# Filler matmuls on TensorE during the opening phases, paced by waits on the image-load, statistics and Vector step semaphores

A Trainium2 kernel in raw Bass, reviewed for correctness before it was run.

## The reference

~~~python
import numpy as np
import jax
import jax.numpy as jnp
def _softmax(x, axis=-1):
    return jax.nn.softmax(x, axis=axis)
def _gelu(x):
    return jax.nn.gelu(x, approximate=True)
def _silu(x):
    return jax.nn.silu(x)
def _sigmoid(x):
    return jax.nn.sigmoid(x)
def _layernorm(x, axis=-1, eps=1e-05):
    m = jnp.mean(x, axis=axis, keepdims=True)
    v = jnp.var(x, axis=axis, keepdims=True)
    return (x - m) / jnp.sqrt(v + eps)
def _scatter_add(tgt, idx, src, axis=0):
    return tgt.at[idx].add(src)
def _segment_sum(src, seg, n):
    return jax.ops.segment_sum(src, seg, n)
kernel_name = 'mk_vit_tower_postln_d1_tok_img256_r4_62a9c7'
def setup_inputs(seed: int=0):
    np.random.seed(seed)
    _w = jnp.asarray
    def _rec_inputs():
        import jax
        import jax.numpy as jnp
        _rk = jax.random.key(seed)
        x = -0.00040386 + 0.999972 * jax.random.normal(jax.random.fold_in(_rk, 1), (4, 3, 224, 224), jnp.float32)
        return x
    x = _rec_inputs()
    def _L0_tok_setup():
        import jax, jax.numpy as jnp
        import numpy as np
        EPS = 1e-05
        P = 8
        DIM = 64
        NUM_TOKENS = 64
        PATCH_DIM = 3 * P * P
        def layernorm(x, g, b):
            mu = jnp.mean(x, axis=-1, keepdims=True)
            var = jnp.mean(jnp.square(x - mu), axis=-1, keepdims=True)
            return (x - mu) * jax.lax.rsqrt(var + EPS) * g + b
        key = jax.random.key(seed)
        ks = jax.random.split(key, 8)
        b, c, h, w = (16, 3, 128, 128)
        x = jax.random.normal(ks[0], (b, c, h, w), dtype=jnp.float32)
        ln1_g = jnp.ones((PATCH_DIM,), jnp.float32)
        ln1_b = jnp.zeros((PATCH_DIM,), jnp.float32)
        W1 = jax.random.normal(ks[1], (PATCH_DIM, DIM), jnp.float32) * 0.02
        b1 = jnp.zeros((DIM,), jnp.float32)
        ln2_g = jnp.ones((DIM,), jnp.float32)
        ln2_b = jnp.zeros((DIM,), jnp.float32)
        Wp1 = jax.random.normal(ks[2], (DIM, DIM), jnp.float32) * 0.02
        bp1 = jnp.zeros((DIM,), jnp.float32)
        lnp_g = jnp.ones((DIM,), jnp.float32)
        lnp_b = jnp.zeros((DIM,), jnp.float32)
        Wp2 = jax.random.normal(ks[3], (DIM, NUM_TOKENS), jnp.float32) * 0.02
        bp2 = jnp.zeros((NUM_TOKENS,), jnp.float32)
        return {'x': x, 'ln1_g': ln1_g, 'ln1_b': ln1_b, 'W1': W1, 'b1': b1, 'ln2_g': ln2_g, 'ln2_b': ln2_b, 'Wp1': Wp1, 'bp1': bp1, 'lnp_g': lnp_g, 'lnp_b': lnp_b, 'Wp2': Wp2, 'bp2': bp2}
    _L0_tok_all = _L0_tok_setup()
    _L0_tok_in = {k: v for k, v in _L0_tok_all.items() if k in ('ln1_g', 'ln1_b', 'W1', 'b1', 'ln2_g', 'ln2_b', 'Wp1', 'bp1', 'lnp_g', 'lnp_b', 'Wp2', 'bp2')}
    del _L0_tok_all
    def _L0_attn_setup():
        import jax, jax.numpy as jnp
        import numpy as np
        TEMPERATURE = 1.0
        W_BLEND = 0.8
        EPS = 1e-12
        def _l2norm(x):
            n = jnp.sqrt(jnp.sum(x * x, axis=-1, keepdims=True))
            return x / jnp.maximum(n, EPS)
        key = jax.random.key(seed)
        feats = jax.random.normal(key, (4, 512, 64), dtype=jnp.float32)
        return {'feats': feats}
    _L0_attn_all = _L0_attn_setup()
    _L0_attn_in = {k: v for k, v in _L0_attn_all.items() if k in ()}
    del _L0_attn_all
    def _L0_ffn_setup():
        import math
        import jax, jax.numpy as jnp
        import numpy as np
        CAPACITY_FACTOR = 1.25
        key = jax.random.key(seed)
        ks = jax.random.split(key, 5)
        B, L, D, F, E = (8, 2048, 64, 256, 8)
        h = jax.random.normal(ks[0], (B, L, D), dtype=jnp.float32)
        gate_w = jax.random.normal(ks[1], (D, E), dtype=jnp.float32) * 0.02
        gate_b = jnp.zeros((E,), dtype=jnp.float32)
        w1 = jax.random.normal(ks[2], (E, D, F), dtype=jnp.float32) * (1.0 / math.sqrt(D))
        b1 = jnp.zeros((E, F), dtype=jnp.float32)
        w2 = jax.random.normal(ks[3], (E, F, D), dtype=jnp.float32) * (1.0 / math.sqrt(F))
        b2 = jnp.zeros((E, D), dtype=jnp.float32)
        return {'h': h, 'gate_w': gate_w, 'gate_b': gate_b, 'w1': w1, 'b1': b1, 'w2': w2, 'b2': b2}
    _L0_ffn_all = _L0_ffn_setup()
    _L0_ffn_in = {k: v for k, v in _L0_ffn_all.items() if k in ('gate_w', 'gate_b', 'w1', 'b1', 'w2', 'b2')}
    del _L0_ffn_all
    return {'x': x, 'L0_tok_ln1_g': _L0_tok_in['ln1_g'], 'L0_tok_ln1_b': _L0_tok_in['ln1_b'], 'L0_tok_W1': _L0_tok_in['W1'], 'L0_tok_b1': _L0_tok_in['b1'], 'L0_tok_ln2_g': _L0_tok_in['ln2_g'], 'L0_tok_ln2_b': _L0_tok_in['ln2_b'], 'L0_tok_Wp1': _L0_tok_in['Wp1'], 'L0_tok_bp1': _L0_tok_in['bp1'], 'L0_tok_lnp_g': _L0_tok_in['lnp_g'], 'L0_tok_lnp_b': _L0_tok_in['lnp_b'], 'L0_tok_Wp2': _L0_tok_in['Wp2'], 'L0_tok_bp2': _L0_tok_in['bp2'], 'L0_ffn_gate_w': _L0_ffn_in['gate_w'], 'L0_ffn_gate_b': _L0_ffn_in['gate_b'], 'L0_ffn_w1': _L0_ffn_in['w1'], 'L0_ffn_b1': _L0_ffn_in['b1'], 'L0_ffn_w2': _L0_ffn_in['w2'], 'L0_ffn_b2': _L0_ffn_in['b2']}
def reference(x, L0_tok_ln1_g, L0_tok_ln1_b, L0_tok_W1, L0_tok_b1, L0_tok_ln2_g, L0_tok_ln2_b, L0_tok_Wp1, L0_tok_bp1, L0_tok_lnp_g, L0_tok_lnp_b, L0_tok_Wp2, L0_tok_bp2, L0_ffn_gate_w, L0_ffn_gate_b, L0_ffn_w1, L0_ffn_b1, L0_ffn_w2, L0_ffn_b2):
    import jax
    import jax.numpy as jnp
    def _L0_tok_ref(x, ln1_g, ln1_b, W1, b1, ln2_g, ln2_b, Wp1, bp1, lnp_g, lnp_b, Wp2, bp2):
        import jax, jax.numpy as jnp
        import numpy as np
        EPS = 1e-05
        P = 8
        DIM = 64
        NUM_TOKENS = 64
        PATCH_DIM = 3 * P * P
        def layernorm(x, g, b):
            mu = jnp.mean(x, axis=-1, keepdims=True)
            var = jnp.mean(jnp.square(x - mu), axis=-1, keepdims=True)
            return (x - mu) * jax.lax.rsqrt(var + EPS) * g + b
        b, c, H, W = x.shape
        hp, wp = (H // P, W // P)
        patches = x.reshape(b, c, hp, P, wp, P)
        patches = jnp.transpose(patches, (0, 2, 4, 3, 5, 1))
        patches = patches.reshape(b, hp * wp, P * P * c)
        tokens = layernorm(patches, ln1_g, ln1_b)
        tokens = tokens @ W1 + b1
        tokens = layernorm(tokens, ln2_g, ln2_b)
        q = tokens
        k = tokens
        tokens = jnp.concatenate([q, k, tokens], axis=1)
        h1 = layernorm(tokens @ Wp1 + bp1, lnp_g, lnp_b)
        h1 = jax.nn.silu(h1)
        return h1 @ Wp2 + bp2
    def _L0_attn_ref(feats):
        import jax, jax.numpy as jnp
        import numpy as np
        TEMPERATURE = 1.0
        W_BLEND = 0.8
        EPS = 1e-12
        def _l2norm(x):
            n = jnp.sqrt(jnp.sum(x * x, axis=-1, keepdims=True))
            return x / jnp.maximum(n, EPS)
        B, N, C = feats.shape
        f = _l2norm(feats.reshape(B * N, C))
        scores = jnp.matmul(f, f.T) / TEMPERATURE
        attn = jax.nn.softmax(scores, axis=-1)
        feats_att = jnp.matmul(attn, f)
        feats_fcm = f * W_BLEND + feats_att * (1.0 - W_BLEND)
        return _l2norm(feats_fcm.reshape(B, N, C))
    def _L0_ffn_ref(h, gate_w, gate_b, w1, b1, w2, b2):
        import math
        import jax, jax.numpy as jnp
        import numpy as np
        CAPACITY_FACTOR = 1.25
        B, L, D = h.shape
        E = gate_w.shape[1]
        T = B * L
        C = max(1, math.ceil(CAPACITY_FACTOR * T / E))
        x = h.reshape(T, D)
        logits = x @ gate_w + gate_b
        probs = jax.nn.softmax(logits, axis=-1)
        idx = jnp.argmax(probs, axis=-1)
        prb = jnp.take_along_axis(probs, idx[:, None], axis=1)[:, 0]
        one_hot = jax.nn.one_hot(idx, E, dtype=jnp.float32)
        pos = (jnp.cumsum(one_hot, axis=0) * one_hot).sum(-1).astype(jnp.int32) - 1
        kept = pos < C
        pos_safe = jnp.where(kept, pos, C)
        buf = jnp.zeros((E, C, D), dtype=h.dtype).at[idx, pos_safe].set(x, mode='drop')
        hmid = jax.nn.relu(jnp.einsum('ecd,edf->ecf', buf, w1) + b1[:, None, :])
        ybuf = jnp.einsum('ecf,efd->ecd', hmid, w2) + b2[:, None, :]
        pos_g = jnp.minimum(pos, C - 1)
        y_tok = ybuf[idx, pos_g] * (prb * kept)[:, None]
        y = y_tok.reshape(B, L, D)
        y = jnp.nan_to_num(y, nan=0.0, posinf=10000.0, neginf=-10000.0)
        return y
    h = _L0_tok_ref(x, L0_tok_ln1_g, L0_tok_ln1_b, L0_tok_W1, L0_tok_b1, L0_tok_ln2_g, L0_tok_ln2_b, L0_tok_Wp1, L0_tok_bp1, L0_tok_lnp_g, L0_tok_lnp_b, L0_tok_Wp2, L0_tok_bp2)
    h = _layernorm(h + _L0_attn_ref(h), axis=-1)
    h = _layernorm(h + _L0_ffn_ref(h, L0_ffn_gate_w, L0_ffn_gate_b, L0_ffn_w1, L0_ffn_b1, L0_ffn_w2, L0_ffn_b2), axis=-1)
    return h
_drawn_inputs = setup_inputs
def setup_inputs(seed=0):
    import zlib
    import numpy as np
    out = dict(_drawn_inputs(seed))
    spreads = {'L0_tok_ln1_g': (1.0, 0.2),
     'L0_tok_ln1_b': (0.0, 0.1),
     'L0_tok_b1': (0.0, 0.1),
     'L0_tok_ln2_g': (1.0, 0.2),
     'L0_tok_ln2_b': (0.0, 0.1),
     'L0_tok_bp1': (0.0, 0.1),
     'L0_tok_lnp_g': (1.0, 0.2),
     'L0_tok_lnp_b': (0.0, 0.1),
     'L0_tok_bp2': (0.0, 0.1),
     'L0_ffn_gate_b': (0.0, 0.1),
     'L0_ffn_b1': (0.0, 0.8),
     'L0_ffn_b2': (0.0, 0.652)}
    factors = {}
    for name, (base, spread) in spreads.items():
        noise = np.random.default_rng([zlib.crc32(name.encode()), seed]).standard_normal(out[name].shape)
        drawn = base * np.exp(spread * noise) if base else spread * noise
        out[name] = jnp.asarray(drawn.astype(out[name].dtype))
    for name, factor in factors.items():
        out[name] = (out[name] * factor).astype(out[name].dtype)
    return out
~~~

## The kernel before

This version passed the check below.

Parts that the change does not touch are left out, as marked.

~~~python
from contextlib import ExitStack
import numpy as np
import concourse.bass as bass
from concourse import mybir
F32 = mybir.dt.float32
F16 = mybir.dt.float16
U32 = mybir.dt.uint32
I32 = mybir.dt.int32
ACT = mybir.ActivationFunctionType
ALU = mybir.AluOpType
AX = mybir.AxisListType
B, CH, IMG, PATCH = 4, 3, 224, 8
HP = IMG // PATCH
ROWS = B * HP
W = HP
D = 64
D2 = 2 * D
PD = CH * PATCH * PATCH
HALF = PD // 2
GW = 4
NB = W // GW
BLK = GW * ROWS
T = ROWS * W
COPIES = 3
E = 8
F = 256
FC = F // 128
CAP = -(-5 * COPIES * T // (4 * E))
KT_FULL = T // 128
KT_REST = T - KT_FULL * 128
KT = KT_FULL + 1
NPAIR = KT_FULL // 2 + 1
LAST = NPAIR - 1
PARTS = [slice(0, (NB - 3) * GW), slice((NB - 3) * GW, (NB - 1) * GW), slice((NB - 1) * GW, W)]
PAIRS = [slice(w, min(w + 2 * GW, W)) for w in range(0, W, 2 * GW)]
EPS = 1e-5
NORM_EPS = 1e-12
BIG = 3.4028234663852886e38
INF_AS = 10000.0
SPLIT = 256.0
WTOP = 8192.0
ACT_WP, DVE_LAST = (2, 3), 1
GROUPS = [range(4), range(4, NB)]
KEYS = [slice(0, 64), slice(64, 128)]
TR_BANK = [0, 2, 0, 2, 2, 2, 0]
SUM_BANK = [3, 2]
H_BANK = [(0, 1, 3)[g % 3] for g in range(NB)]
F_BANK = [0, 1, 0, 1, 2, 3, 0]
def layout():
    at, n = {}, 0
    for name, width in (("w1t", 2 * 2 * D), ("g1", 2), ("bl1", 2), ("b1", 1), ("wp1", D), ("g2", 1), ("bl2", ROWS),
                        ("bp1", D), ("centre", D2), ("ident", 128), ("pair", 2),
                        ("gp", 1), ("bp", 1), ("wp2", D2), ("bp2", D), ("stack", D), ("base", ROWS), ("image", ROWS),
                        ("ramp", E), ("gate_b", E), ("gate_w", E), ("eb1", E * FC), ("b2", E // 2)):
        at[name] = slice(n, n + width)
        n += width
    return at, n
AT, PACKED = layout()
EARLY = AT["pair"].stop
def pack(v):
    c = np.zeros((128, PACKED), np.float32)
    def put(name, a):
        c[:a.shape[0], AT[name]] = a.reshape(a.shape[0], -1)
    put("ident", np.eye(128))
    put("stack", np.tile(np.eye(D), (2, 1)))
    b, hp = np.divmod(np.arange(ROWS), HP)
    put("base", COPIES * (b[:, None] < b[None, :]) + (b[:, None] == b[None, :]) * (hp[:, None] < hp[None, :]))
    put("image", b[:, None] == b[None, :])
    put("ramp", np.tile(E - np.arange(E), (128, 1)))
# ... lines 70 to 74 left out
    def image_order(a):
        return a.reshape(PATCH * PATCH, CH, -1).transpose(1, 0, 2).reshape(2, HALF, -1).transpose(1, 0, 2)
    w = image_order(v["L0_tok_W1"])
    put("w1t", np.stack([w, w], 2))
# ... lines 79 to 85 left out
    put("bl2", np.tile(v["L0_tok_ln2_b"][:, None], (1, ROWS)))
    for name, key in (("bp1", "tok_bp1"), ("bp2", "tok_bp2"), ("gate_b", "ffn_gate_b")):
        put(name, np.tile(v["L0_" + key], (128, 1)))
# ... lines 89 to 99 left out
def vit_layer(nc, packed, select, x, w1, w2, out):
    with ExitStack() as ctx:
        def sb(name, shape, dt=F32):
            return ctx.enter_context(nc.sbuf_tensor(name, shape, dt))
        def sem(name):
            return ctx.enter_context(nc.semaphore(name))
        pk = sb("pk", [128, PACKED])
        def packed_at(name, n=128):
            return pk[0:n, AT[name]]
        ident = packed_at("ident")
        w1t = packed_at("w1t", HALF).rearrange("p (c k d) -> p c k d", c=2, k=2)
        sel = sb("sel", [E, E // 2 * D2], F16)
        img = sb("img", [ROWS, CH * PATCH, W, PATCH])
        xn = sb("xn", [ROWS, W, PD])
        xt = sb("xt", [HALF, 2, 2, BLK])
        stats = sb("stats", [ROWS, W, 6])
        ones_col = sb("ones_col", [128, 1])
        half_neg = sb("half_neg", [ROWS, W])
# ... lines 118 to 143 left out
        QH = sb("QH", [128, T], F16)
        QL = sb("QL", [128, T], F16)
        KHL = sb("KHL", [128, KT * 128], F16)
# ... lines 147 to 155 left out
        NE = 4
# ... lines 157 to 188 left out
        pre = sb("pre", [ROWS, E, W])
        rk = sb("rk", [ROWS, 3, E, W])
        rk_small = sb("rk_small", [ROWS, 4, E])
        kept = sb("kept", [ROWS, COPIES, W])
        rkw = sb("rkw", [ROWS, 3, W])
        o_all = xn[:].rearrange("p w f -> p (w f)").rearrange("p (c w d) -> p c w d", c=COPIES, d=D)
        pS = ctx.enter_context(nc.psum_tensor("pS", [128, 4, 512], F32))
        pR = ctx.enter_context(nc.psum_tensor("pR", [128, 4, 512], F32))
        pAV = pR[:, 0, 0:BLK]
        pY = [pR[:, 1 + i, 0:BLK] for i in range(2)]
        pM = pR[:, 3, :]
        pA = pM[0:ROWS, 0:GW * D].rearrange("p (w d) -> p w d", d=D)
        pDen = pM[0:ROWS, GW * D:GW * D + GW]
        pHot = pR[0:E, 0, 0:BLK]
        pLog = pM[0:ROWS, 0:GW * E].rearrange("p (w e) -> p w e", e=E)
        ld_img, ld_pack, ld_rest, ld_w1, ld_w2 = (sem(n) for n in ("ld_img", "ld_pack", "ld_rest", "ld_w1", "ld_w2"))
        zeroed = sem("zeroed")
        dv = sem("dv")
        dvp = sem("dvp")
        dvc = sem("dvc")
        dvf = sem("dvf")
        s_proot_in, s_proot = sem("s_proot_in"), sem("s_proot")
        s_froot_in, s_froot = sem("s_froot_in"), sem("s_froot")
        s_wts = sem("s_wts")
        s_wp2 = sem("s_wp2")
        s_bias = sem("s_bias")
        s_b1 = sem("s_b1")
        s_b1c = sem("s_b1c")
        s_biasc = sem("s_biasc")
        s_wmax_in, s_wmax = sem("s_wmax_in"), sem("s_wmax")
        s_wscale = sem("s_wscale")
        s_wcut = sem("s_wcut")
        s_ln1 = sem("s_ln1")
        s_xn = sem("s_xn")
        s_xa = sem("s_xa")
        s_tr = sem("s_tr")
        s_trc = sem("s_trc")
        s_mm = sem("s_mm")
        s_u = sem("s_u")
        s_ssq = sem("s_ssq")
        s_mm1 = sem("s_mm1")
        s_p = sem("s_p")
        s_sq = sem("s_sq")
        s_z = sem("s_z")
        s_zt = sem("s_zt")
        s_zc = sem("s_zc")
        s_sc = sem("s_sc")
        s_mm2 = sem("s_mm2")
        s_h = sem("s_h")
        s_hsq = sem("s_hsq")
        s_f = sem("s_f")
# ... lines 240 to 282 left out
        st_out = sem("st_out")
        ctx.enter_context(nc.allow_non_contiguous_dma(reason="a few hundred gains and biases, one to a partition"))
        block = ctx.enter_context(nc.Block())
        img_src = x.rearrange("b c (h q) w -> b h c (q w)", q=PATCH)
        def load_image(eng, b):
            for c in range(CH):
                dst = img[b * HP:(b + 1) * HP, c * PATCH:(c + 1) * PATCH].rearrange("p q w r -> p (q w r)")
                eng.dma_start(dst, img_src[b, :, c]).then_inc(ld_img, 16)
        def store(eng, n, c, b):
            w0, w1_ = PARTS[n].start, PARTS[n].stop
# ... lines 293 to 296 left out
        def _(sp):
            for b in (0, 1):
                load_image(sp, b)
            sp.wait_ge(ld_img, CH * B * 16)
            sp.dma_start(pk[:, EARLY:], packed[:, EARLY:]).then_inc(ld_rest, 16)
            for half in range(2):
                sp.dma_start(ew1[half * D:(half + 1) * D], w1.rearrange("e d f -> d e f")).then_inc(ld_w1, 16)
# ... lines 304 to 390 left out
        def _(act):
            act.dma_start(pk[:, 0:EARLY], packed[:, 0:EARLY]).then_inc(ld_pack, 16)
            for b in (2, 3):
                load_image(act, b)
            def copy_patches(g):
# ... lines 396 to 398 left out
                b = TR_BANK[g]
                nc.scalar.copy(xt[:, g % 2], pS[0:HALF, b:b + 2, 0:BLK]).then_inc(s_trc, 1)
            def copy_tokens(g):
                if g == 0:
# ... lines 403 to 412 left out
            def silu(g):
# ... lines 414 to 416 left out
                nc.scalar.activation(zc[:, g % 2], pS[:, 2 + g % 2, 0:2 * ROWS], ACT.Identity,
                                     bias=packed_at("bp"), scale=packed_at("gp")).then_inc(s_zc, 1)
                act.wait_ge(s_zc, 2 * g + 1)
                nc.scalar.activation(th[:, g % 2], zc[:, g % 2], ACT.Tanh, scale=0.5).then_inc(s_zc, 1)
            def square_h(g):
                act.wait_ge(s_h, g + 1)
                q = slice(g * GW, (g + 1) * GW)
                nc.scalar.square(tb[:, q], h_all[:, q]).then_inc(s_hsq, 1)
# ... lines 425 to 430 left out
            def copy_f(g):
                act.wait_ge(s_ft, g + 1)
                q = slice(g * BLK, (g + 1) * BLK)
                nc.scalar.copy(QH[:, q], pS[:, F_BANK[g], 0:BLK]).then_inc(s_ftc, 1)
                nc.scalar.copy(fT[:, q], pS[0:D, F_BANK[g], 0:BLK]).then_inc(s_ftc, 1)
            def copy_f2(k):
                act.wait_ge(s_f2, k + 1)
# ... lines 438 to 501 left out
            copy_f2(3)
            def exponentials(j, first, after_experts=True):
                for p in range(NPAIR):
                    act.wait_ge(s_S, add(j * NPAIR, p + 1))
# ... lines 506 to 510 left out
                    if p < LAST:
                        o, i = ex[:, p % NE], pS[:, 2 * (p % 2):2 * (p % 2) + 2, 0:BLK]
                    else:
                        o, i = ex[:, p % NE, 0], pS[:, 2 * (p % 2), 0:BLK]
                    nc.scalar.activation(o, i, ACT.Exp, scale=1.0 / (SPLIT * SPLIT)).then_inc(s_exp, 1)
                    if p == 1 and not first:
                        square_rows(2 * (j - 1), 1)
                    if p == 4 and not first:
                        square_rows(2 * (j - 1) + 1, 2)
                    if p == 7 and not first:
                        keep_h2(j - 1)
                    if p == 10 and not first:
                        copy_columns(j - 1, 0)
                act.wait_ge(s_av, add(j * NPAIR, NPAIR))
# ... lines 525 to 541 left out
            def copy_mask(j, p):
                act.wait_ge(s_mask, add(j * 4, p + 1))
                if not (isinstance(j, int) and j == 0):
                    act.wait_ge(s_part, add(j * 4, p - 1))
                nc.scalar.copy(msk[:, p], pAV).then_inc(s_mskc, 1)
# ... lines 547 to 549 left out
            def relus(j, slot=0, last_post=False):
                for p in range(4):
                    if p == 1:
                        act.wait_ge(s_es, NPAIR * NB if slot else add(j * NPAIR, 2 * NPAIR))
                    for i in range(4):
                        e, k = 2 * p + i % 2, i // 2
                        act.wait_ge(s_l1, add(j * E * FC, 4 * p + i + 1))
                        act.wait_ge(s_l2, add(j * 4, p + 1))
                        nc.scalar.activation(hm[p % 2][:, i], pS[:, i, 0:BLK], ACT.Relu,
                                             bias=eb1s[:, FC * e + k:FC * e + k + 1]).then_inc(s_relu, 1)
                        if p == 0 and i == 1:
                            gate_exp(j)
                    if p == 0:
                        act.wait_ge(s_turn, add(j, 1))
                        nc.scalar.copy(hotT[:], pHot).then_inc(s_hott, 1)
                    elif p < 3 or not last_post:
                        copy_mask(j, p - 1)
                    if last_post and p < 3:
                        keep_dropped(0, p)
                    if slot and p < 3:
                        keep_dropped(1, p)
                    if p == 2 and last_post:
                        copy_mask(j, p)
                    if p == 3:
# ... lines 574 to 576 left out
                if last_post:
                    copy_columns(NB - 1, 1)
            exponentials(0, True)
            exponentials(1, False, after_experts=False)
            act.wait_ge(s_wscale, 1)
            relus(0)
            with act.Fori(2, NB - 1) as j:
                exponentials(j, False)
                relus(j - 1)
            exponentials(NB - 1, False)
            relus(NB - 2, last_post=True)
            relus(NB - 1, slot=1)
            for c in range(COPIES):
                keep_dropped(2, c)
            for c in range(COPIES):
                act.wait_ge(s_out, 2 * COPIES + c + 1)
                for b in (2, 3):
                    store(act, 2, c, b)
        @block.tensor
        def _(pe):
            MM = pe.matmul
            pe.sem_inc(s_l2, 2)
            pe.wait_ge(ld_pack, 16)
            for c in range(2):
                MM(pR[:, 3, 64:65], w1t[:, c].rearrange("p k d -> p (k d)"), packed_at("bl1", HALF)[:, c:c + 1],
                   start=(c == 0), stop=(c == 1))
            MM(pR[0:ROWS, 3, 128:128 + D], packed_at("bl2", D), packed_at("wp1", D),
               start=True, stop=True).then_inc(s_bias, 1)
            pe.wait_ge(s_b1, 1)
            MM(pR[:, 3, 65:66], packed_at("centre"), b1c[:, 0:1], start=True, stop=True).then_inc(s_b1c, 1)
            def tokenize(g):
                pe.wait_ge(s_xn, g + 1)
                pe.wait_ge(s_xa, g + 1)
                if g == 6:
                    pe.wait_ge(s_p, 2)
                elif g >= 2:
                    pe.wait_ge(s_trc, {2: 1, 3: 2, 4: 4, 5: 5}[g])
                for w in range(GW):
                    for c in range(2):
                        i = pe.transpose(pS[0:HALF, TR_BANK[g] + c, w * ROWS:(w + 1) * ROWS],
                                         xn[:, g * GW + w, c * HALF:(c + 1) * HALF], ident[0:ROWS, 0:ROWS])
                i.then_inc(s_tr, 1)
            def project(g):
                pe.wait_ge(s_trc, g + 1)
                if g == 0:
                    pe.wait_ge(s_wts, 1)
                if g >= 2:
                    pe.wait_ge(s_u, 2 * (g - 1))
                for c in range(2):
                    x2 = xt[:, g % 2, c].rearrange("p (q h r) -> p h q r", q=2, h=2)
                    for h in range(2):
                        i = MM(pR[h * D:(h + 1) * D, g % 2, 0:2 * ROWS], w1g[:, c], x2[:, h],
                               start=(c == 0), stop=(c == 1))
                i.then_inc(s_mm, 1)
            def square_sums(g):
# ... lines 632 to 634 left out
                for q in range(2):
                    w = g * GW + 2 * q
                    i = MM(pR[0:ROWS, SUM_BANK[g // 4], w:w + 2], usq[:, g % 2, q * ROWS:(q + 1) * ROWS],
                           packed_at("pair"), start=True, stop=True)
                i.then_inc(s_ssq, 1)
            def second_product(group):
                pe.wait_ge(s_trc, group[-1] + 1)
                for g in group:
                    for q in range(2):
                        o = (g % 2) * GW * D + q * D2
                        i = MM(pS[0:ROWS, (g - group[0]) // 2, o:o + D2], ucols[:, g, q * ROWS:(q + 1) * ROWS],
                               wp1d[:].rearrange("p h d -> p (h d)"), start=True, stop=True)
                i.then_inc(s_mm1, 1)
            def turn_z(g):
                pe.wait_ge(s_z, g // 2 + 1)
                if g >= 2:
                    pe.wait_ge(s_zc, 2 * (g - 2) + 1)
                for q in range(2):
                    w = g * GW + 2 * q
                    i = pe.transpose(pS[:, 2 + g % 2, q * ROWS:(q + 1) * ROWS],
                                     tc[:, w:w + 2].rearrange("p w d -> p (w d)"), ident[0:ROWS, 0:ROWS])
                i.then_inc(s_zt, 1)
            def third_product(g):
                pe.wait_ge(s_sc, g + 1)
                if g >= 3:
                    pe.wait_ge(s_h, g - 2)
                for q in range(2):
                    i = MM(pR[0:ROWS, H_BANK[g], q * D2:(q + 1) * D2], sc[:, g % 2, q * ROWS:(q + 1) * ROWS], wp2h[:],
                           start=True, stop=True)
                i.then_inc(s_mm2, 1)
            def turn_f(g):
                pe.wait_ge(s_fd, g + 1)
                if g < 2:
                    pe.wait_ge(s_p, 4)
                elif F_BANK[g] >= 2:
                    pe.wait_ge(s_zc, 2 * NB)
                else:
                    last_use = max(k for k in range(g) if F_BANK[k] == F_BANK[g])
                    pe.wait_ge(s_ftc, 2 * (last_use + 1))
                    pe.wait_ge(s_ql, last_use + 1)
                for w in range(GW):
                    i = pe.transpose(pS[:, F_BANK[g], w * ROWS:(w + 1) * ROWS],
                                     fdup[:, g * GW + w].rearrange("p a d -> p (a d)"), ident[0:ROWS, 0:ROWS])
                i.then_inc(s_ft, 1)
            for group in GROUPS:
                a, n = group[0], len(group)
                for i in range(n + 2):
                    if i < n:
                        tokenize(a + i)
                    if 1 <= i <= n:
                        project(a + i - 1)
                    if i >= 2:
                        square_sums(a + i - 2)
                second_product(group)
            pe.wait_ge(s_wp2, 1)
            for group in GROUPS:
                a, n = group[0], len(group)
                for i in range(n + 1):
                    if i < n:
                        turn_z(a + i)
                    if i:
                        third_product(a + i - 1)
            def back_to_rows(k):
                pe.wait_ge(s_ftc, 2 * min(-(-1024 * (k + 1) // BLK), NB))
                for n in range(8 * k, min(8 * k + 8, KT)):
                    m = 128 if n < KT_FULL else KT_REST
                    i = pe.transpose(pR[0:m, k, (n % 8) * D:(n % 8 + 1) * D], fT[:, n * 128:n * 128 + m],
                                     ident[0:D, 0:D])
                i.then_inc(s_f2, 1)
            for g in (0, 1, 2, 3):
                turn_f(g)
            pe.wait_ge(s_h, NB)
            back_to_rows(0)
            turn_f(4)
            turn_f(5)
            back_to_rows(1)
            turn_f(6)
            def scores(j, first, p):
                if p < 2:
                    if not first:
                        pe.wait_ge(s_exp, j * NPAIR)
                else:
                    pe.wait_ge(s_exp, add(j * NPAIR, p - 1))
                tiles = 2 if p < LAST else 1
                for t in range(tiles):
                    k0 = (2 * p + t) * 128
                    o = pS[:, 2 * (p % 2) + t, 0:BLK]
                    for r in KEYS:
                        MM(o[r], KHL[:, k0 + r.start:k0 + r.stop], QH[:, bass.ds(j * BLK, BLK)], start=True, stop=False)
                    for r in KEYS:
                        i = MM(o[r], KHL[:, k0 + r.start:k0 + r.stop], QL[:, bass.ds(j * BLK, BLK)],
                               start=False, stop=True)
                i.then_inc(s_S, 1)
            def values(j, first, second, p):
                pe.wait_ge(s_exp, add(j * NPAIR, p + 1))
                if p == 0 and not first:
                    pe.wait_ge(s_att, j)
                    if second:
                        pe.wait_ge(s_mskc, add(j * 4, -4))
                if p < LAST:
                    for t in range(2):
                        i = MM(pR[t * D:(t + 1) * D, 0, 0:BLK], f2[:, 2 * p + t], ex[:, p % NE, t],
                               start=(p == 0), stop=(p == LAST - t))
                else:
                    i = MM(pR[0:D, 0, 0:BLK], f2[:, 2 * p], ex[:, p % NE, 0],
                           start=False, stop=True)
                i.then_inc(s_av, 1)
            def post_sums(j):
                pe.wait_ge(s_den, add(j, 1))
                pe.wait_ge(s_att, add(j, 1))
                if not (isinstance(j, int) and j == 0):
                    pe.wait_ge(s_lm, j)
                for w in range(GW):
                    q = slice(w * ROWS, (w + 1) * ROWS)
                    MM(pDen[:, w:w + 1], esum[:, 0, q], ones_col[:], start=True, stop=True)
                for w in range(GW):
                    q = slice(w * ROWS, (w + 1) * ROWS)
                    i = MM(pA[:, w], att[:, q], packed_at("stack"), start=True, stop=True)
                i.then_inc(s_pnum, 1)
            def post_cols(j):
                pe.wait_ge(s_h2d, add(j * 2, 2))
                for w in range(GW):
                    i = pe.transpose(pM[:, w * ROWS:(w + 1) * ROWS], h2dup[:, w].rearrange("p a d -> p (a d)"),
                                     ident[0:ROWS, 0:ROWS])
                i.then_inc(s_h2t, 1)
            def post_gate(j):
                pe.wait_ge(s_x16, add(j, 1))
                for w in range(GW):
                    i = MM(pLog[:, w], xcol[:, w * ROWS:(w + 1) * ROWS], packed_at("gate_w"), start=True, stop=True)
                i.then_inc(s_log, 1)
            def post_turn(j):
                pe.wait_ge(s_hot, add(j, 1))
                for w in range(GW):
                    i = pe.transpose(pHot[:, w * ROWS:(w + 1) * ROWS], hot[:, w], ident[0:ROWS, 0:ROWS])
                i.then_inc(s_turn, 1)
            def expert_mask(j, p):
                pe.wait_ge(s_hott, add(j, 1))
                if p:
                    pe.wait_ge(s_mskc, add(j * 4, p))
                MM(pAV, sel[:, p * D2:(p + 1) * D2], hotT[:], start=True, stop=True).then_inc(s_mask, 1)
            def rows_back(j):
                pe.wait_ge(s_part, add(j * 4, 6))
                for w in range(GW):
                    i = MM(pA[:, w], yacc[:, w * ROWS:(w + 1) * ROWS], packed_at("stack"), start=True, stop=True)
                i.then_inc(s_yb, 1)
            def attention(j, first, second=True):
                for p in range(NPAIR + 1):
                    if p < NPAIR:
                        scores(j, first, p)
                    if p:
                        values(j, first, second, p - 1)
                    if first and p == 0:
                        back_to_rows(2)
                        back_to_rows(3)
                        pe.wait_ge(s_f2c, 4)
                    if not first:
                        if p == 0:
                            post_sums(j - 1)
                        if p == 4 and second:
                            pe.wait_ge(s_proot_in, add(j * 2, -1))
                            rows_back(j - 2)
# ... lines 796 to 820 left out
            def queue_bases():
# ... lines 822 to 824 left out
                MM(pM[0:ROWS, E:2 * E], packed_at("image", ROWS), rk_small[:, 0],
                   start=True, stop=True).then_inc(s_cnt, 1)
            def experts(j, last_post=False, slot=0):
                last = slot == 1
# ... lines 829 to 864 left out
            pe.wait_ge(zeroed, 5)
            attention(0, True)
            attention(1, False, second=False)
            pe.wait_ge(ld_w2, 32)
# ... lines 869 to 873 left out
            attention(NB - 1, False)
            experts(NB - 2, last_post=True)
            experts(NB - 1, slot=1)
        @block.vector
        def _(dve):
            V = nc.vector
            class Steps:
                def __init__(self, s, base=0):
                    self.s, self.base, self.n = s, base, 0
                def __call__(self, ins):
                    self.n += 1
                    ins.then_inc(self.s, 1)
                    dve.wait_ge(self.s, add(self.base, self.n))
            step = Steps(dv)
            def bc(ap, n=D):
                return ap.unsqueeze(ap.ndim).broadcast_to([*ap.shape, n])
# ... lines 890 to 905 left out
            for c in range(2):
                step(V.tensor_scalar(w1g[:, c], w1g[:, c], cen[0:HALF, 2 + c:3 + c], None, ALU.subtract))
            step(V.tensor_scalar(wp1g[:], packed_at("wp1"), g2, None, ALU.mult))
            step(V.tensor_reduce(cen[:, 4:5], wp1g[:], AX.X, ALU.add))
            step(V.tensor_scalar(cen[:, 5:6], cen[:, 4:5], 1.0 / D, None, ALU.mult))
            dve.wait_ge(zeroed, 3)
            for half in range(2):
                r = slice(half * D, (half + 1) * D)
                step(V.tensor_scalar(wp1d[r, half], wp1g[r], cen[r, 5:6], None, ALU.subtract))
            dve.sem_inc(s_wts, 1)
            dve.wait_ge(s_bias, 1)
            step(V.tensor_tensor(b1c[:, 0:1], pR[:, 3, 64:65], packed_at("b1"), ALU.add))
            step(V.tensor_tensor(bias2[:], pR[0:ROWS, 3, 128:128 + D], packed_at("bp1", ROWS), ALU.add))
            dve.sem_inc(s_b1, 1)
            step(V.tensor_reduce(cen[0:ROWS, 6:7], bias2[:], AX.X, ALU.add))
            step(V.tensor_scalar(cen[0:ROWS, 7:8], cen[0:ROWS, 6:7], 1.0 / D, None, ALU.mult))
            step(V.tensor_scalar(bias2[:], bias2[:], cen[0:ROWS, 7:8], None, ALU.subtract))
            dve.wait_ge(s_b1c, 1)
            step(V.tensor_copy(b1c[:, 1:2], pR[:, 3, 65:66]))
            dve.sem_inc(s_biasc, 1)
            V.memset(ones_run[:], 1.0)
            def first_norm(w0, w1_):
                for w in range(w0, w1_):
                    i = V.bn_stats(stats[:, w], img[:, :, w, :])
                step(i)
                me, mo, ve, vo = (stats[:, w0:w1_, k] for k in (1, 4, 2, 5))
                var, r, t, dif, dif2, vsum, mu = (small[:, k, w0:w1_] for k in (0, 1, 11, 8, 9, 10, 7))
                step(V.tensor_tensor(dif, me, mo, ALU.subtract))
                step(V.tensor_tensor(t, me, mo, ALU.add))
                step(V.tensor_tensor(dif2, dif, dif, ALU.mult))
                step(V.tensor_tensor(vsum, ve, vo, ALU.add))
                step(V.tensor_scalar(dif2, dif2, 0.25, EPS, ALU.mult, ALU.add))
                step(V.scalar_tensor_tensor(var, vsum, 1.0 / PD, dif2, ALU.mult, ALU.add))
                step(V.tensor_scalar(mu, t, 0.5, None, ALU.mult))
                inverse_root(var, r, t)
                V.scalar_tensor_tensor(small[:, 6, w0:w1_], mu, -1.0, r, ALU.mult, ALU.mult).then_inc(s_ln1, 1)
                for w in range(w0, w1_):
                    if w % GW in ACT_WP:
                        continue
                    i = V.tensor_scalar(xn[:, w].rearrange("p (a r) -> p a r", r=PATCH), img[:, :, w, :],
                                        small[:, 7, w:w + 1], small[:, 1, w:w + 1], ALU.subtract, ALU.mult)
                    if w % GW == DVE_LAST:
                        i.then_inc(s_xn, 1)
            dve.wait_ge(ld_img, CH * B * 16)
            first_norm(0, 4 * GW)
            first_norm(4 * GW, W)
            def wps(group):
                return slice(group[0] * GW, (group[-1] + 1) * GW)
            def token_roots(n):
                q = wps(GROUPS[n])
                dve.wait_ge(s_ssq, GROUPS[n][-1] + 1)
                step(V.tensor_scalar(small[:, 2, q], pR[0:ROWS, SUM_BANK[n], q], 1.0 / D, EPS, ALU.mult, ALU.add))
                inverse_root(small[:, 2, q], small[:, 3, q], small[:, 11, q])
            def take_second(k):
                p = PAIRS[k]
                dve.wait_ge(s_mm1, k // 2 + 1)
                u = pS[0:ROWS, k % 2, 0:(p.stop - p.start) * D].rearrange("p (w d) -> p w d", d=D)
                step(V.tensor_tensor(tc[:, p], u, bc(small[:, 3, p]), ALU.mult))
                V.tensor_tensor(ta[:, p], tc[:, p], rows(bias2[:], p.stop - p.start), ALU.add).then_inc(s_p, 1)
            def third_sums(n):
                q = wps(GROUPS[n])
                for k in (2 * n, 2 * n + 1):
                    dve.wait_ge(s_sq, k + 1)
                    i = V.tensor_reduce(small[:, 9, PAIRS[k]], tb[:, PAIRS[k]], AX.X, ALU.add)
                step(i)
                step(V.tensor_scalar(small[:, 4, q], small[:, 9, q], 1.0 / D, EPS, ALU.mult, ALU.add))
            def third_norm(n, y):
                for k in (2 * n, 2 * n + 1):
                    V.tensor_tensor(tc[:, PAIRS[k]], ta[:, PAIRS[k]], bc(small[:, y, PAIRS[k]]),
# ... lines 975 to 986 left out
            def silu(g):
                dve.wait_ge(s_zc, 2 * (g + 1))
                if g >= 2:
                    dve.wait_ge(s_mm2, g - 1)
                V.scalar_tensor_tensor(sc[:, g % 2], th[:, g % 2], 1.0, zc[:, g % 2], ALU.add, ALU.mult).then_inc(s_sc, 1)
            def take_h(g):
                dve.wait_ge(s_mm2, g + 1)
                u = pR[0:ROWS, H_BANK[g], 0:GW * D].rearrange("p (w d) -> p w d", d=D)
                V.tensor_tensor(h_all[:, g * GW:(g + 1) * GW], u, rows(packed_at("bp2", ROWS), GW), ALU.add).then_inc(s_h, 1)
            def h_sums(n, x):
                q = wps(GROUPS[n])
# ... lines 998 to 1000 left out
            def h_scale(n, y):
                q = wps(GROUPS[n])
                step(V.tensor_scalar(small[:, 10, q], small[:, y, q], 1.0 / NORM_EPS, SPLIT, ALU.min, ALU.mult))
                dve.wait_ge(s_h, GROUPS[n][-1] + 1)
            def unit_vectors(g):
                q = slice(g * GW, (g + 1) * GW)
                V.tensor_tensor(f_all[:, q], h_all[:, q], bc(small[:, 10, q]), ALU.mult).then_inc(s_f, 1)
            def split_f(g):
                q = slice(g * BLK, (g + 1) * BLK)
                dve.wait_ge(s_ftc, 2 * (g + 1))
                V.tensor_tensor(QL[:, q], pS[:, F_BANK[g], 0:BLK], QH[:, q], ALU.subtract).then_inc(s_ql, 1)
                V.tensor_copy(KHL[0:D, q], QH[0:D, q]).then_inc(s_khl, 1)
                dve.wait_ge(s_ql, g + 1)
                V.tensor_copy(KHL[D:D2, q], QL[D:D2, q]).then_inc(s_khl, 1)
            dve.wait_ge(ld_rest, 16)
            token_roots(0)
            take_second(0)
            take_second(1)
            third_sums(0)
            q = wps(GROUPS[0])
            inverse_root(small[:, 4, q], small[:, 5, q], small[:, 11, q])
            third_norm(0, 5)
            token_roots(1)
            silu(0)
            take_second(2)
            silu(1)
            take_h(0)
            take_second(3)
            silu(2)
            take_h(1)
            silu(3)
            take_h(2)
            take_h(3)
            third_sums(1)
            h_sums(0, 5)
            flat = small[:].rearrange("p k w -> p (k w)")
            first = len(GROUPS[0]) * GW
            inverse_root(flat[:, 4 * W + first:5 * W + first], flat[:, 8 * W + first:9 * W + first], small[:, 11])
            third_norm(1, 8)
            h_scale(0, 9)
            unit_vectors(0)
            unit_vectors(1)
            silu(4)
            silu(5)
            take_h(4)
            unit_vectors(2)
            unit_vectors(3)
            silu(6)
            take_h(5)
            take_h(6)
            h_sums(1, 6)
            q = wps(GROUPS[1])
            inverse_root(small[:, 6, q], small[:, 8, q], small[:, 11, q])
            h_scale(1, 8)
            for g in GROUPS[1]:
                unit_vectors(g)
            for g in range(NB):
                split_f(g)
            dve.wait_ge(ld_w1, 32)
            V.tensor_reduce(wmax[:, 0:1], ew1[:].rearrange("p e f -> p (e f)"), AX.X, ALU.max,
                            apply_absolute_value=True).then_inc(s_wmax_in, 1)
            expert_scale()
            NPOST = 22
            def post_steps(j, at):
                s = Steps(dvp, j * NPOST)
                s.n = at
                return s
            def post_blend(j, s):
                dve.wait_ge(s_pnum, add(j, 1))
                s(V.reciprocal(ps_small[:, 0], pDen))
                s(V.tensor_scalar(ps_small[:, 0], ps_small[:, 0], 0.2, None, ALU.mult))
                s(V.tensor_tensor(pt[:, 0], pA, bc(ps_small[:, 0]), ALU.mult))
                s(V.scalar_tensor_tensor(pt[:, 1], f_all[:, bass.ds(j * GW, GW)], 0.8, pt[:, 0], ALU.mult, ALU.add))
                dve.sem_inc(s_pt, 1)
            def post_length(j):
                dve.wait_ge(s_psq, add(j * 2, 1))
# ... lines 1077 to 1110 left out
            def post_weight(j, s):
# ... lines 1112 to 1114 left out
                s(V.tensor_scalar(weight[:], ps_small[:, 11], wmax[0:ROWS, 6:7], None, ALU.mult))
                assert s.n in (NPOST, NPOST + 2)
            def take_rows(j):
                dve.wait_ge(s_yb, add(j, 1))
                V.tensor_tensor(y_row, pA, bc(weight[:]), ALU.mult).then_inc(s_y, 1)
            def sums(j, first, second=True):
                for p in range(NPAIR):
                    dve.wait_ge(s_exp, add(j * NPAIR, p + 1))
# ... lines 1123 to 1134 left out
                    if not first:
# ... lines 1136 to 1142 left out
                        if p == 4:
                            post_variance(j - 1, s)
                        if p == 6 and second:
                            take_rows(j - 2)
                        if p == 11:
                            post_split(j - 1, s, 0)
                last = isinstance(j, int) and j == NB - 1
                if not first and not last:
                    post_route(j - 1, s)
# ... lines 1152 to 1156 left out
            NFIN = 7
            NCOMBINE = 6
# ... lines 1159 to 1274 left out
def kernel(**inputs):
# ... lines 1276 to 1280 left out
    args = [nc.dram_tensor(n, a.shape, mybir.dt.from_np(a.dtype), kind="ExternalInput").ap()
            for n, a in arrays.items()]
    out = nc.dram_tensor("out_h", (B, COPIES * HP * W, D), F32, kind="ExternalOutput").ap()
# ... lines 1284 to 1287 left out
~~~

## The change

The PE array clock drops when TensorE is idle, and the opening phases leave it idle while the image loads and while the Vector engine works out the normalisation roots. The change fills those gaps with products of `ident` and the first 256 packed columns, written to an unused part of `pS` and never read. Each product is released by the progress of the work it waits beside: image DMAs, every second `bn_stats`, the step counter `dv`, or `s_h` and `s_zc`. The `FILL` numbers `images`, `sums` and `unit` are tied to the Vector program by asserts.

~~~diff
--- before.py
+++ after.py
@@ -41,8 +41,9 @@
 WTOP = 8192.0
 ACT_WP, DVE_LAST = (2, 3), 1
 GROUPS = [range(4), range(4, NB)]
 KEYS = [slice(0, 64), slice(64, 128)]
+FILL = {"images": 17, "stats": 18, "norm": 36, "sums": 101, "unit": 115}
 TR_BANK = [0, 2, 0, 2, 2, 2, 0]
 SUM_BANK = [3, 2]
 H_BANK = [(0, 1, 3)[g % 3] for g in range(NB)]
 F_BANK = [0, 1, 0, 1, 2, 3, 0]
@@ -209,8 +210,9 @@
         dvf = sem("dvf")
         s_proot_in, s_proot = sem("s_proot_in"), sem("s_proot")
         s_froot_in, s_froot = sem("s_froot_in"), sem("s_froot")
         s_wts = sem("s_wts")
+        s_half = sem("s_half")
         s_wp2 = sem("s_wp2")
         s_bias = sem("s_bias")
         s_b1 = sem("s_b1")
         s_b1c = sem("s_b1c")
@@ -603,8 +605,10 @@
             MM(pR[0:ROWS, 3, 128:128 + D], packed_at("bl2", D), packed_at("wp1", D),
                start=True, stop=True).then_inc(s_bias, 1)
             pe.wait_ge(s_b1, 1)
             MM(pR[:, 3, 65:66], packed_at("centre"), b1c[:, 0:1], start=True, stop=True).then_inc(s_b1c, 1)
+            def idle_product():
+                MM(pS[:, 3, 256:512], ident, pk[:, 0:256], start=True, stop=True)
             def tokenize(g):
                 pe.wait_ge(s_xn, g + 1)
                 pe.wait_ge(s_xa, g + 1)
                 if g == 6:
@@ -675,8 +679,20 @@
                 for w in range(GW):
                     i = pe.transpose(pS[:, F_BANK[g], w * ROWS:(w + 1) * ROWS],
                                      fdup[:, g * GW + w].rearrange("p a d -> p (a d)"), ident[0:ROWS, 0:ROWS])
                 i.then_inc(s_ft, 1)
+            for n in range(3, CH * B + 1):
+                pe.wait_ge(ld_img, 16 * n)
+                idle_product()
+                idle_product()
+            for n in range(2, 2 * GW):
+                pe.wait_ge(s_half, n)
+                idle_product()
+                if n % 2:
+                    idle_product()
+            for n in range(FILL["stats"], FILL["norm"], 2):
+                pe.wait_ge(dv, n)
+                idle_product()
             for group in GROUPS:
                 a, n = group[0], len(group)
                 for i in range(n + 2):
                     if i < n:
@@ -688,8 +704,16 @@
                 second_product(group)
             pe.wait_ge(s_wp2, 1)
             for group in GROUPS:
                 a, n = group[0], len(group)
+                if a:
+                    pe.wait_ge(s_h, a)
+                    pe.wait_ge(s_zc, 2 * a)
+                    idle_product()
+                    idle_product()
+                    for k in range(FILL["sums"] - 4, FILL["sums"] + 10, 2):
+                        pe.wait_ge(dv, k)
+                        idle_product()
                 for i in range(n + 1):
                     if i < n:
                         turn_z(a + i)
                     if i:
@@ -703,8 +727,13 @@
                 i.then_inc(s_f2, 1)
             for g in (0, 1, 2, 3):
                 turn_f(g)
             pe.wait_ge(s_h, NB)
+            idle_product()
+            idle_product()
+            for k in range(FILL["unit"] - 2, FILL["unit"] + 11, 2):
+                pe.wait_ge(dv, k)
+                idle_product()
             back_to_rows(0)
             turn_f(4)
             turn_f(5)
             back_to_rows(1)
@@ -926,8 +955,10 @@
             V.memset(ones_run[:], 1.0)
             def first_norm(w0, w1_):
                 for w in range(w0, w1_):
                     i = V.bn_stats(stats[:, w], img[:, :, w, :])
+                    if w % 2 == 0 and w < 4 * GW:
+                        i.then_inc(s_half, 1)
                 step(i)
                 me, mo, ve, vo = (stats[:, w0:w1_, k] for k in (1, 4, 2, 5))
                 var, r, t, dif, dif2, vsum, mu = (small[:, k, w0:w1_] for k in (0, 1, 11, 8, 9, 10, 7))
                 step(V.tensor_tensor(dif, me, mo, ALU.subtract))
@@ -946,8 +977,9 @@
                                         small[:, 7, w:w + 1], small[:, 1, w:w + 1], ALU.subtract, ALU.mult)
                     if w % GW == DVE_LAST:
                         i.then_inc(s_xn, 1)
             dve.wait_ge(ld_img, CH * B * 16)
+            assert step.n == FILL["images"], step.n
             first_norm(0, 4 * GW)
             first_norm(4 * GW, W)
             def wps(group):
                 return slice(group[0] * GW, (group[-1] + 1) * GW)
@@ -1032,8 +1064,9 @@
             take_h(2)
             take_h(3)
             third_sums(1)
             h_sums(0, 5)
+            assert step.n + 1 == FILL["sums"], step.n
             flat = small[:].rearrange("p k w -> p (k w)")
             first = len(GROUPS[0]) * GW
             inverse_root(flat[:, 4 * W + first:5 * W + first], flat[:, 8 * W + first:9 * W + first], small[:, 11])
             third_norm(1, 8)
@@ -1048,8 +1081,9 @@
             silu(6)
             take_h(5)
             take_h(6)
             h_sums(1, 6)
+            assert step.n + 1 == FILL["unit"], step.n
             q = wps(GROUPS[1])
             inverse_root(small[:, 6, q], small[:, 8, q], small[:, 11, q])
             h_scale(1, 8)
             for g in GROUPS[1]:
~~~

## The check

The check is the build for the chip, then a run in the instruction-level simulator with its race detector on. The run must end, and the outputs must be finite and agree with the reference within bounds. The ways it can end:

A. it passes
B. a data race: two accesses to the same memory (SBUF, PSUM or DRAM) that nothing orders, a PSUM bank conflict among them
C. a semaphore race: a wait that different increments can meet, or an increment or clear that is not ordered with a wait and can change what the wait sees
D. deadlock or hang: instructions wait on each other for ever, whether the build finds the cycle, the simulator stops, or the run times out
E. NaN or inf turns up in an output or on the way
F. wrong values: finite, but they differ from the reference by more than the check allows
G. a read of memory that was never written or still holds another tile's data, or an access out of bounds
H. the build refuses the kernel: no space, an operand or instruction that the hardware rules do not allow, or a check of the builder such as low-precision accumulation
I. the chip stops the program with an error

## The review, before the run

**PSUM target.** `idle_product` writes `pS[:, 3, 256:512]` on all partitions. That is 256 fp32 columns inside one bank.
- First site: it runs before any `tokenize`, so nothing has used `pS` yet. The later `tokenize(1)` into banks 2 and 3 is also PE work, in program order.
- Second site, before `turn_z(4)`: ACT's last reads of bank 3 are `copy_patches(5)` and `silu(3)`. The first is covered by `second_product`'s wait for `s_trc` 7. The second is covered by `pe.wait_ge(s_zc, 2 * a)`, that is 8, while the read posts 7. `take_second` reads banks 0 and 1 only.
- Third site, after `turn_f(3)`: the last reader of bank 3 is `silu(5)`. `third_product(6)` waited for `s_sc` 7, and DVE's `silu(6)` posts that only after `s_zc` 14. `turn_f(0..3)` use banks 0 and 1, and `turn_f(5)` takes bank 3 later.
- `start=True` clears written-bits in bank 3, but no accumulation group is open there.

**Operands.** `w1t` is 2·2·64 = 256 columns, so `pk[:, 0:256]` is exactly `w1t`, with rows 96 to 127 zero from `pack`. `ident` also lies below `EARLY`. PE has already waited for `ld_pack` 16. The later load writes `pk[:, EARLY:]`, which is disjoint. No uninitialised or NaN reads.

**`s_half`.** `w % 2 == 0 and w < 4 * GW` gives w = 0, 2, …, 14, so 8 increments. The waits are 2 to 7. The `bn_stats` that also goes through `step(i)` has w = 15 or 27, so no instruction gets two increments. DVE alone increments it, in order.

**`dv`.** It has one producer, and every step is followed by a wait.
- From 17, the first norm takes 8 steps plus the root. The value 36 implies 11 steps per root.
- With 11, the steps before `FILL["sums"]` are 17 + 16 + 10 + 5·11 + 2 = 100, taking `h_sums` as 2. Then 100 + 11 + 1 + 2 = 114 for `unit`. Both asserts are consistent.
- The waits run to 34, 109 and 125. The counter reaches 36, 111 and 126 at the corresponding places.

**Deadlock.**
- The first waits need only DVE work whose PE inputs, `s_bias` and `s_b1c`, are already issued.
- The second set ends at 109. `turn_z(4)` already needs `s_z` 3, which `third_norm(1, 8)` can supply only after step 111, so no new cycle appears.
- The third set needs only `h_sums(1, 6)` and a root, after all `take_h`.

**`ld_img`: the least trusted place.** `load_image` issues twelve DMAs, six from SP and six from ACT, all with `.then_inc(ld_img, 16)`. Nothing orders them with each other.
- Until now the visible waits asked for `CH * B * 16` = 192. Only all twelve together can meet that, so the value is unambiguous whatever the completion order.
- The new loop is `for n in range(3, CH * B + 1): pe.wait_ge(ld_img, 16 * n)`, asking for 48, 64, …, 176 and then 192.
- The wait for 48 can be met by three DMAs from SP, three from ACT, or any mixture. It can also be met by parts of more than three, since the engines that a DMA runs on finish independently.
- The Trainium skill's DMA page ("DMA: Bandwidth & Descriptors") says completion is not FIFO even per issuing engine. It also says two DMAs in flight on one semaphore can satisfy an intermediate count before the earlier one has landed.

The idle product does not read the image, so no wrong data follows. A detector that checks the semaphore itself need not care: the increments satisfying 48 are not determined, and a fourth DMA's increment is not ordered after them. The `s_half` and `dv` waits escape this because each has a single in-order producer. What could save the version is a checker that reports only conflicting memory accesses, or accepts partial counts of DMAs.

**Numerics.** No live value changes, so the output should match if the run ends.

Chances: A 0.37, B 0.04, C 0.53, D 0.02, E 0.005, F 0.01, G 0.01, H 0.01, I 0.005.

Forecast: C.

## The result

The version failed with a semaphore race.

~~~text
SemaphoreRace: PE (I-1113) waits for semaphore $100 ld_img >= 48, which can be met by SP (I-52) (incremented it to 16), SP (I-53) (incremented it to 32), Activation (I-297) (incremented it to 48) and also by SP (I-57) (incremented it to 160), Activation (I-301) (incremented it to 176), Activation (I-302) (incremented it to 192): on hardware the wait may pass after either.
~~~

## The repair

A later version passed the same check. Against the failing version:

~~~diff
--- before.py
+++ after.py
@@ -196,19 +196,20 @@
         pS = ctx.enter_context(nc.psum_tensor("pS", [128, 4, 512], F32))
         pR = ctx.enter_context(nc.psum_tensor("pR", [128, 4, 512], F32))
         pAV = pR[:, 0, 0:BLK]
         pY = [pR[:, 1 + i, 0:BLK] for i in range(2)]
         pM = pR[:, 3, :]
         pA = pM[0:ROWS, 0:GW * D].rearrange("p (w d) -> p w d", d=D)
         pDen = pM[0:ROWS, GW * D:GW * D + GW]
         pHot = pR[0:E, 0, 0:BLK]
         pLog = pM[0:ROWS, 0:GW * E].rearrange("p (w e) -> p w e", e=E)
-        ld_img, ld_pack, ld_rest, ld_w1, ld_w2 = (sem(n) for n in ("ld_img", "ld_pack", "ld_rest", "ld_w1", "ld_w2"))
+        ld_img = [sem(f"ld_img{c}") for c in range(CH)]
+        ld_pack, ld_rest, ld_w1, ld_w2 = (sem(n) for n in ("ld_pack", "ld_rest", "ld_w1", "ld_w2"))
         zeroed = sem("zeroed")
         dv = sem("dv")
         dvp = sem("dvp")
         dvc = sem("dvc")
         dvf = sem("dvf")
         s_proot_in, s_proot = sem("s_proot_in"), sem("s_proot")
         s_froot_in, s_froot = sem("s_froot_in"), sem("s_froot")
         s_wts = sem("s_wts")
         s_half = sem("s_half")
@@ -280,32 +281,35 @@
         s_cntc = sem("s_cntc")
         s_drop = sem("s_drop")
         s_od = sem("s_od")
         s_oc = sem("s_oc")
         s_out = sem("s_out")
         st_out = sem("st_out")
         ctx.enter_context(nc.allow_non_contiguous_dma(reason="a few hundred gains and biases, one to a partition"))
         block = ctx.enter_context(nc.Block())
         img_src = x.rearrange("b c (h q) w -> b h c (q w)", q=PATCH)
-        def load_image(eng, b):
+        def load_images(eng, images):
             for c in range(CH):
-                dst = img[b * HP:(b + 1) * HP, c * PATCH:(c + 1) * PATCH].rearrange("p q w r -> p (q w r)")
-                eng.dma_start(dst, img_src[b, :, c]).then_inc(ld_img, 16)
+                for b in images:
+                    dst = img[b * HP:(b + 1) * HP, c * PATCH:(c + 1) * PATCH].rearrange("p q w r -> p (q w r)")
+                    eng.dma_start(dst, img_src[b, :, c]).then_inc(ld_img[c], 16)
+        def wait_images(eng, channels):
+            for c in channels:
+                eng.wait_ge(ld_img[c], B * 16)
         def store(eng, n, c, b):
             w0, w1_ = PARTS[n].start, PARTS[n].stop
             dst = out[b].rearrange("(c h w) d -> c h (w d)", c=COPIES, h=HP)[c]
             src = o_all[b * HP:(b + 1) * HP, c, w0:w1_].rearrange("p w d -> p (w d)")
             eng.dma_start(dst[:, w0 * D:w1_ * D], src).then_inc(st_out, 16)
         @block.sync
         def _(sp):
-            for b in (0, 1):
-                load_image(sp, b)
-            sp.wait_ge(ld_img, CH * B * 16)
+            load_images(sp, (0, 1))
+            wait_images(sp, range(CH))
             sp.dma_start(pk[:, EARLY:], packed[:, EARLY:]).then_inc(ld_rest, 16)
             for half in range(2):
                 sp.dma_start(ew1[half * D:(half + 1) * D], w1.rearrange("e d f -> d e f")).then_inc(ld_w1, 16)
             sp.dma_start(ew2[:], w2.rearrange("e (c p) d -> p (e c) d", p=128)).then_inc(ld_w2, 16)
             sp.dma_start(sel[:], select).then_inc(ld_w2, 16)
             for n in (0, 1):
                 for c in range(COPIES):
                     sp.wait_ge(s_out, n * COPIES + c + 1)
                     for b in range(B):
@@ -386,20 +390,19 @@
             post(NB - 1)
             dropped(NB - 1)
             last_roots(NB - 3)
             finite(NB - 2)
             last_roots(NB - 2)
             last_roots(NB - 1)
         @block.scalar
         def _(act):
             act.dma_start(pk[:, 0:EARLY], packed[:, 0:EARLY]).then_inc(ld_pack, 16)
-            for b in (2, 3):
-                load_image(act, b)
+            load_images(act, (2, 3))
             def copy_patches(g):
                 act.wait_ge(s_tr, g + 1)
                 if g >= 2:
                     act.wait_ge(s_mm, g - 1)
                 b = TR_BANK[g]
                 nc.scalar.copy(xt[:, g % 2], pS[0:HALF, b:b + 2, 0:BLK]).then_inc(s_trc, 1)
             def copy_tokens(g):
                 if g == 0:
                     act.wait_ge(s_biasc, 1)
@@ -674,27 +677,25 @@
                     pe.wait_ge(s_zc, 2 * NB)
                 else:
                     last_use = max(k for k in range(g) if F_BANK[k] == F_BANK[g])
                     pe.wait_ge(s_ftc, 2 * (last_use + 1))
                     pe.wait_ge(s_ql, last_use + 1)
                 for w in range(GW):
                     i = pe.transpose(pS[:, F_BANK[g], w * ROWS:(w + 1) * ROWS],
                                      fdup[:, g * GW + w].rearrange("p a d -> p (a d)"), ident[0:ROWS, 0:ROWS])
                 i.then_inc(s_ft, 1)
-            for n in range(3, CH * B + 1):
-                pe.wait_ge(ld_img, 16 * n)
-                idle_product()
-                idle_product()
-            for n in range(2, 2 * GW):
+            for c in range(CH):
+                for n in range(5):
+                    idle_product()
+                wait_images(pe, [c])
+            for n in range(1, 2 * GW):
                 pe.wait_ge(s_half, n)
                 idle_product()
-                if n % 2:
-                    idle_product()
             for n in range(FILL["stats"], FILL["norm"], 2):
                 pe.wait_ge(dv, n)
                 idle_product()
             for group in GROUPS:
                 a, n = group[0], len(group)
                 for i in range(n + 2):
                     if i < n:
                         tokenize(a + i)
                     if 1 <= i <= n:
@@ -971,19 +972,19 @@
                 inverse_root(var, r, t)
                 V.scalar_tensor_tensor(small[:, 6, w0:w1_], mu, -1.0, r, ALU.mult, ALU.mult).then_inc(s_ln1, 1)
                 for w in range(w0, w1_):
                     if w % GW in ACT_WP:
                         continue
                     i = V.tensor_scalar(xn[:, w].rearrange("p (a r) -> p a r", r=PATCH), img[:, :, w, :],
                                         small[:, 7, w:w + 1], small[:, 1, w:w + 1], ALU.subtract, ALU.mult)
                     if w % GW == DVE_LAST:
                         i.then_inc(s_xn, 1)
-            dve.wait_ge(ld_img, CH * B * 16)
+            wait_images(dve, range(CH))
             assert step.n == FILL["images"], step.n
             first_norm(0, 4 * GW)
             first_norm(4 * GW, W)
             def wps(group):
                 return slice(group[0] * GW, (group[-1] + 1) * GW)
             def token_roots(n):
                 q = wps(GROUPS[n])
                 dve.wait_ge(s_ssq, GROUPS[n][-1] + 1)
                 step(V.tensor_scalar(small[:, 2, q], pR[0:ROWS, SUM_BANK[n], q], 1.0 / D, EPS, ALU.mult, ALU.add))
~~~

## Why

The fault is in the new loop on TensorE:

`for n in range(3, CH * B + 1):`
`pe.wait_ge(ld_img, 16 * n)`

Its waits ask for 48, 64, …, 176 and finally 192 on one semaphore. That semaphore receives twelve increments of 16, since `load_image` issues `CH` DMAs for each of `B` images. Six are issued by SP (`for b in (0, 1):`) and six by ACT (`for b in (2, 3):`), each with `.then_inc(ld_img, 16)`. No line orders one of these DMAs after another, on the same queue or across the two queues.

The wait for 48 can be met by any three sixteens out of twelve. In the order of the simulated run the first three came from SP, SP and Activation and brought the count to 16, 32 and 48. The tool then names the three that came last, which brought it to 160, 176 and 192. Since the DMAs are unordered, those three could equally have been first. Two different sets of increments can meet one wait, so passing it says nothing definite about which loads have landed. That is the message `which can be met by ... and also by ...`.

The version before waited on `ld_img` for `CH * B * 16` = 192 wherever its wait is printed. All twelve increments are needed to reach 192, so only one set can meet it. It passed with the same twelve unordered DMAs. The shared semaphore was therefore sound until partial counts were waited on.

The repair splits the semaphore: `ld_img = [sem(f"ld_img{c}") for c in range(CH)]`. `load_images` posts each DMA to `ld_img[c]`, so each semaphore gets `B` = 4 increments, two from SP and two from ACT. Every wait goes through `eng.wait_ge(ld_img[c], B * 16)`, which asks for 64, the whole total of that semaphore. No wait on the image loads is left on a partial count, so each of them is met by one set whatever the completion order. This cures the ambiguity, because a passed wait now means that one channel of all four images has landed. TensorE keeps its pacing in three stages through `wait_images(pe, [c])`. The changed waits on SP and DVE follow from the split and ask for the same loads as before.

Three other parts of the repair do not bear on the race:
- the channel loop placed outside the image loop in `load_images`, which only changes issue order;
- the five products before each channel wait;
- the `s_half` loop, which now starts at 1 with one product a trip.

`s_half` has a single in-order incrementer, DVE. The `dv` waits and the two later filler sites are not changed by the repair, so they stand in a version that passed.

The tool output shows one report, for the wait at 48. By the same arithmetic the waits from 64 to 176 are open too, but no run shows a report for them. Dropping the partial waits and waiting once for 192 on the original semaphore should also satisfy the check; not run.

## On a chip

On the code shown, output values would not be harmed: the filler reads only `ident` and `pk[:, 0:256]`, which the wait on `ld_pack` covers, its product is never read, and DVE still waits for all 192 before using `img`. The timing of the filler could vary, since the Trainium skill's page "DMA: Bandwidth & Descriptors" says that with two DMAs in flight on one semaphore, the later one's early completions can fill an intermediate count before the earlier one has landed. No chip run is shown.

## The review in hindsight

The review chose the right letter and named the right wait. The deciding step was the contrast between the old wait, "Only all twelve together can meet that", and the new one, where "The wait for 48 can be met by three DMAs from SP, three from ACT, or any mixture." It then kept apart two questions: whether wrong data follows (no, the product does not read the image) and whether the semaphore itself is ambiguous (yes).

It also explained why `s_half` and `dv` escape, through a single in-order producer. The repaired version bears this out: it keeps the `dv` waits and the `s_half` waits from 2 to 7, and it passed.

The 0.37 left on a pass rested on whether the checker objects to a wait that guards no data, or to partial counts of DMAs. The code alone could not settle that, but the check's own words for ending C, "a wait that different increments can meet", set no condition on guarded data, so the doubt was larger than they support. No other flaw shows.

## What to carry to other kernels

When a change adds a wait on an existing DMA semaphore, count all the increments that can reach it and check whether the awaited value is their full total. A partial count over unordered DMAs can be met by different sets; here it was reported as a semaphore race, even though the wait only paced work that reads none of the loaded data. For progress in stages, give each stage its own semaphore and wait for that semaphore's whole total. Waits on rising counts were accepted here where a single engine's own compute instructions made the increments in order; DMAs issued by one engine are not such a case.
